# A change to a kernel

A Trainium2 kernel in raw Bass. Each change is traced through the code before it is run; then its result is given, and at the end why.

## The inputs

The reference program's inputs, by name, type and shape:

~~~text
x: float32 [4, 1024, 256]
ctx_1024: float32 [4, 77, 256]
L0_xattn_Wq: float32 [256, 1024]
L0_xattn_bq: float32 [1024]
L0_xattn_Wk: float32 [256, 1024]
L0_xattn_bk: float32 [1024]
L0_xattn_Wv: float32 [256, 1024]
L0_xattn_bv: float32 [1024]
L0_xattn_Wo: float32 [1024, 256]
L0_xattn_bo: float32 [256]
L0_xattn_gamma: float32 [256]
L0_xattn_beta: float32 [256]
L0_ffn_Wg: float32 [256, 32]
L0_ffn_W1: float32 [32, 256, 128]
L0_ffn_W2: float32 [32, 128, 256]
L0_ffn_W3: float32 [32, 256, 128]
L0_ffn_Ws1: float32 [256, 256]
L0_ffn_Ws2: float32 [256, 256]
L0_ffn_Ws3: float32 [256, 256]
~~~

## The kernel

This version passes the check below. Parts that the changes do not touch are left out, as marked.

~~~python
from contextlib import ExitStack
import concourse.bass as bass
from concourse import mybir
F32 = mybir.dt.float32
BF16 = mybir.dt.bfloat16
I32 = mybir.dt.int32
U32 = mybir.dt.uint32
ALU = mybir.AluOpType
ACT = mybir.ActivationFunctionType
AX = mybir.AxisListType.X
P = 128
BANK = 512
RSQRT_SEED = 0x5F3759DF
NEWTON = 3
RSQRT_OPS = 3 + 3 * NEWTON
def attention_moe_kernel(nc, x, ctx, Wq, bq, Wk, bk, Wv, bv, Wo, bo, gamma, beta,
                         Wg, W1, W2, W3, Ws1, Ws2, Ws3, out):
    B, S, D = x.shape
    SK = ctx.shape[1]
    HD = Wq.shape[1]
    DH = 64
    NH = HD // DH
    E, _, H = W1.shape
    HS = Ws1.shape[1]
    TOPK = 4
    EPS_LN, EPS_ATT = 1e-5, 1e-3
    T = B * S
    KC = D // P
    HP = HD // P
    HK = NH * SK
    CK = (HK + P - 1) // P
    HKP = CK * P
    BK = B * SK
    HB = BANK // SK
    SB = -(-NH // HB)
    TG = 4
    GT = TG * P
    NT = T // P
    NG = NT // TG
    CAP = 4 * T * TOPK // E
    REG = CAP + P
    DUMMY = E * REG
    TRASH = DUMMY + P
    ROW = D + 2 * E
    Y_AT, W_AT = D, D + E
    NX = 8
    BLOCKS = -(-((T * TOPK + E * (P - 1)) // P) // NX) * NX
    LAG = 3
    TURNS = BLOCKS // NX
    YPAIRS = TOPK * T
    YROWS = YPAIRS + 2 * E * P
    EW = 3 * D
    EARLY = 5
    MID = NG // 2
    RING = 4
# ... lines 56 to 58 left out
    lists = nc.dram_tensor("expert_lists", [TRASH + P, ROW], F32, kind="Internal").ap()
    xn2T_d = nc.dram_tensor("xn2T_d", [NG, P, KC * GT], F32, kind="Internal").ap()
    x2_d = nc.dram_tensor("x2_d", [T, D], F32, kind="Internal").ap()
    y_d = nc.dram_tensor("y_d", [YROWS, D], F32, kind="Internal").ap()
    with ExitStack() as stack:
        def sb(name, shape, dt=F32, scope=stack):
            return scope.enter_context(nc.sbuf_tensor(name, shape, dt))
        def sem(name):
            return stack.enter_context(nc.semaphore(name))
# ... lines 68 to 70 left out
        AVO = KC * HK + CK * D
        avo = big[:, a_at:a_at + B * AVO].rearrange("p (b n) -> p b n", b=B)
        A = avo[:, :, 0:KC * HK].rearrange("p b (k n) -> p k b n", k=KC)
        VO = avo[:, :, KC * HK:AVO].rearrange("p b (c n) -> p b c n", c=CK)
        MIDDLE = (a_at + (B - 1) * AVO) // EW
# ... lines 76 to 79 left out
        before = sb("before", [P, P], BF16)
# ... lines 81 to 99 left out
        before_sum = sb("before_sum", [P, 2, E], BF16)
# ... lines 101 to 106 left out
        NB = 3 * HP + KC
# ... lines 108 to 169 left out
        gsum = sb("gsum", [P, E], scope=p1)
        pos = sb("pos", [P, TG, E], scope=p1)
# ... lines 172 to 197 left out
        psum = stack.enter_context(nc.psum_tensor("psum", [P, 8 * BANK], F32))
        def bank(i, n=1):
            return psum[:, i * BANK:(i + n) * BANK]
# ... lines 201 to 230 left out
        def wait(eng, name, n):
            if not isinstance(n, int) or n > 0:
                eng.wait_ge(s[name] if isinstance(name, str) else name, n)
        def counter(eng, name, first, by):
            due = eng.alloc_register(f"due_{name}")
            eng.reg_mov(due, first)
            def wait_due(n):
                if isinstance(n, int):
                    wait(eng, name, n)
                else:
                    eng.wait_ge(s[name], due)
                    eng.reg_add(due, due, by)
            return wait_due
        def ago(j, p, d):
            return j + (p - d) // 2, (p - d) % 2
        def live(j, p):
            return not isinstance(j, int) or 0 <= 2 * j + p < NG
        def tile_ago(j, p, t, d):
            return (*ago(j, p, -((t - d) // TG)), (t - d) % TG)
        def num(j, p, t=None):
            return j * 2 + p if t is None else j * (2 * TG) + (p * TG + t)
        def wrap(n, size):
            return n % size
        def phase1(eng, step):
            for g in range(2):
                for t in range(TG):
                    step(0, g, t)
            with eng.Fori(1, NG // 2) as j:
                for p in range(2):
                    for t in range(TG):
                        step(j, p, t)
        def drain(step, first, last):
            for n in range(first, last + 1):
                step(NG // 2, n // TG, n % TG)
        def turns(eng, stages, order, load_turn=None):
            def turn(i, qs, skip):
                of_turn = load_turn(i) if load_turn else None
                for q in qs:
                    for lag in order:
                        if not skip(q, lag):
                            stages[lag](i + (q - lag) // NX, (q - lag) % NX, of_turn and of_turn(q, lag))
            turn(0, range(NX), lambda q, lag: q < lag)
            with eng.Fori(1, TURNS) as i:
                turn(i, range(NX), lambda q, lag: False)
            turn(TURNS, range(LAG), lambda q, lag: q >= lag)
        def table(eng, name, row, n, max_val):
            regs = [eng.alloc_register(f"{name}{k}") for k in range(n)]
            def load_turn(i):
                eng.reg_load(regs, tab[row:row + 1, bass.ds(i * NX, n)])
                values = [eng.snap(r, min_val=0, max_val=max_val) for r in regs]
                return lambda q, lag: values[q - lag + LAG] if q - lag + LAG < n else None
# ... lines 282 to 302 left out
        def p0_bank(q):
            return bank(number[q] % 8)
        def phase0_over(eng):
            eng.wait_ge(s["ln1_ready"], 1)
            eng.wait_ge(s["p0_act"], len(moved_by["act"]))
            eng.wait_ge(s["p0_dve"], len(moved_by["dve"]))
# ... lines 309 to 355 left out
            def step(j, p, t):
                jn, pn = ago(j, p, -1)
                if live(j, p):
                    wait(sp, "xn_ready", num(j, p, t) + 1)
                    load_x(jn, pn, t)
                if live(j, p):
                    sp.dma_start(y_d[bass.ds(num(j, p, t) * GT, GT), :].rearrange("(p r) d -> p r d", p=P),
                                 zero[:, :].unsqueeze(1).to_broadcast([P, TG, D])).then_inc(s["zeroed"], 16)
                if t == 2 and live(j, p):
                    wait(sp, "x2_ready", num(*ago(j, p, 1)) * TG)
                    sp.dma_start(xres[:, p, :, :], xt[bass.ds(num(j, p) * GT, GT), :]
                                 .rearrange("(t p) d -> p t d", p=P)).then_inc(ld_xres[p], 16)
                if t == 3 and live(*ago(j, p, 1)):
                    jh, ph = ago(j, p, 1)
                    wait(sp, "x2_ready", (num(jh, ph) + 1) * TG)
                    sp.dma_start(x2_d[bass.ds(num(jh, ph) * GT, GT), :].rearrange("(t p) d -> p t d", p=P),
                                 x2[:, ph, :, :]).then_inc(x2_stored[ph], 16)
                if t == 1 and live(*ago(j, p, 2)):
                    jh, ph = ago(j, p, 2)
                    wait(sp, "xn2T_sbuf", (num(jh, ph) + 1) * 2)
                    sp.dma_start(xn2T_d[bass.ds(num(jh, ph), 1), :, :].rearrange("o p n -> (o p) n"),
                                 xn2T[:, :, :].rearrange("p k n -> p (k n)")).then_inc(s["xn2T_stored"], 16)
# ... lines 378 to 435 left out
            def load_turn(i, of_turn):
                for q in range(NX):
                    wait(sp, "xbT_psum", (i - 1) * NX + (q + 1))
                    wait(sp, "yrow_ready", (i - 1) * NX + (q + 1))
                    wait(sp, "eh_ready", (i - 1) * NX + (q + 1))
                    sp.dma_start(xblk[:, q, :], lists[bass.ds(of_turn(q, 0), P), :]).then_inc(ld_x[q], 16)
# ... lines 442 to 478 left out
        def _(pool):
# ... lines 480 to 508 left out
            pool.affine_select(out=upto[:, :, :], in_=upto[:, :, :], compare_op=ALU.is_ge, fill=0.0, base=0,
                               pattern=[[1, E], [-1, E]], channel_multiplier=0).then_inc(s["upto_ready"], 1)
            pool.wait_ge(s["ld_bc"], 32)
            slots_due = counter(pool, "slot_ready", 1, 1)
            def step(j, p, t):
                if live(j, p):
                    wait(pool, "inverted", num(j, p, t) + 1)
                    e3 = sm[:, t % 2, 0:HK].rearrange("p (h k) -> p h k", h=NH)
                    pool.tensor_tensor(e3, e3, sinv[:, t % 2, :].unsqueeze(2).to_broadcast([P, NH, SK]), ALU.mult
                                       ).then_inc(s["probs_ready"], 1)
                if t == 0 and live(*ago(j, p, 1)):
                    jh, ph = ago(j, p, 1)
                    wait(pool, ld_xres[ph], (jh + 1) * 16)
                    pool.tensor_tensor(xres[:, ph, :, :], xres[:, ph, :, :],
                                       beta_b[:, :].unsqueeze(1).to_broadcast([P, TG, D]), ALU.add
                                       ).then_inc(s["xb_ready"], 1)
                if t >= 2 and live(*ago(j, p, 2)):
                    jh, ph = ago(j, p, 2)
                    if t == 2:
                        wait(pool, "rows_ready", (num(jh, ph) + 1) * TG)
                        wait(pool, "rows_of_y_ready", num(jh, ph) + 1)
                        wait(pool, "weights_ready", num(jh, ph) + 1)
                        slots_due(num(jh, ph) + 1)
                    for tt in ((0, 1) if t == 2 else (2, 3)):
                        for k in range(TOPK):
                            pool.indirect_dma_start(
                                out=lists, out_offset=bass.IndirectOffsetOnAxis(ap=slot[:, ph, tt, k:k + 1], axis=0),
                                in_=rows[:, ph, tt, :], in_offset=None).then_inc(lists_ready[ph], 16)
            phase1(pool, step)
            drain(step, 0, 2 * TG - 1)
            pool.wait_ge(s["zeroed"], 16 * NT)
            outputs_due = counter(pool, "eo_ready", NX + 1, 1)
            def scatter_block(i, q):
                wait(pool, "yrow_ready", i * NX + (q + 1))
                outputs_due(i * NX + (q + 1))
                pool.indirect_dma_start(
                    out=y_d, out_offset=bass.IndirectOffsetOnAxis(ap=yrow[:, q:q + 1], axis=0),
                    in_=eo[:, q, :], in_offset=None).then_inc(scattered[q], 16)
# ... lines 547 to 551 left out
        def p0_copy(eng, dst, src, bias=None):
# ... lines 553 to 585 left out
        def _(act):
# ... lines 587 to 593 left out
            def norm_x(j, p, t):
                wait(act, "ln1g_ready", num(j, p) + 1)
                wait(act, "res_ready", num(j, p, t) + (1 - TG))
                wait(act, ld_xin[t], (num(j, p) + 1) * 16)
                nc.scalar.activation(xn[:, t, :], xin[:, t, :], ACT.Identity, scale=ln1g[:, p, t, 0:1],
                                     bias=ln1g[:, p, t, 1:2]).then_inc(s["xn_ready"], 1)
            def move_xnT(j, p, t):
                wait(act, "scores_psum", (num(j, p, t) - 1) * SB)
                wait(act, "xt_psum", num(j, p, t) + 1)
                nc.scalar.activation(xnT[:, t % 2, :, :].rearrange("p k n -> p (k n)"), pt_ps[:, HKP:HKP + D], ACT.Copy
                                     ).then_inc(s["xnT_sbuf"], 1)
            def move_xn2T(jh, ph, half):
                g = num(jh, ph)
                wait(act, "xn2T_stored", g * 16)
                wait(act, "xn2T_psum", g * 2 + (half + 1))
                nc.scalar.activation(xn2T[:, :, half * 2 * P:(half + 1) * 2 * P],
                                     m_ps.rearrange("p (k n) -> p k n", k=KC), ACT.Copy).then_inc(s["xn2T_sbuf"], 1)
# ... lines 611 to 615 left out
            def step(j, p, t):
                jh, ph = ago(j, p, 1)
                j2, p2 = ago(j, p, 2)
                if t == 1 and live(j2, p2):
                    wait(act, "slot_e_ready", num(j2, p2))
                    wait(act, "prefix_psum", num(j2, p2) + 1)
                    nc.scalar.activation(pos[:, :, :].rearrange("p t e -> p (t e)"), m_ps[:, 0:TG * E], ACT.Copy
                                         ).then_inc(s["pos_sbuf"], 1)
                if t == 3 and live(jh, ph):
                    move_xn2T(jh, ph, 0)
                jn, pn, tn = tile_ago(j, p, t, -1)
                if live(j, p) and live(jn, pn):
                    move_xnT(jn, pn, tn)
                if t == 0 and live(j2, p2):
                    wait(act, "lshifted", num(j2, p2) + 1)
                    nc.scalar.activation(lexp[:, :, :], lexp[:, :, :], ACT.Exp).then_inc(s["lexped"], 1)
                if live(j, p):
                    n = num(j, p, t)
                    wait(act, "inverted", n - 1)
                    wait(act, "pt_psum", (n - 1) * 3)
                    for h in range(NH):
                        if h % HB == 0:
                            wait(act, "nmax_ready", n * 2 + (1 if h < 2 * HB else 2))
                        last = nc.scalar.activation(sm[:, t % 2, h * SK:(h + 1) * SK], head_scores(h, h + 1), ACT.Exp,
                                                    bias=nmax[:, t % 2, h:h + 1], accum_out=ssum[:, t % 2, h:h + 1])
                        if h % HB == HB - 1 or h == NH - 1:
                            last.then_inc(s["exped"], 1)
                if t == 3 and live(jh, ph):
                    move_xn2T(jh, ph, 1)
                jm, pm, tm = tile_ago(j, p, t, 1)
                if live(jm, pm):
                    m = num(jm, pm, tm)
                    for c in range(0, CK, 4):
                        wait(act, "out_psum", m - 1)
                        wait(act, "pt_psum", m * 3 + (c // 4 + 1))
                        k = min(4, CK - c)
                        nc.scalar.activation(pT[:, tm % 2, c:c + k, :].rearrange("p c n -> p (c n)"),
                                             pt_ps[:, c * P:(c + k) * P], ACT.Copy).then_inc(s["pT_sbuf"], 1)
                jx, px, tx = tile_ago(j, p, t, -2)
                if live(jx, px):
                    norm_x(jx, px, tx)
                if t == 3 and live(jh, ph):
                    wait(act, "lshifted", num(jh, ph))
                    wait(act, "logits_psum", num(jh, ph) + 1)
                    nc.scalar.activation(logits[:, :, :].rearrange("p t e -> p (t e)"), m_ps[:, 0:TG * E], ACT.Copy
                                         ).then_inc(s["logits_sbuf"], 1)
                if t == 2 and live(jh, ph):
                    for tt in range(TG):
                        wait(act, lists_ready[ph], jh * (16 * TG * TOPK))
                        wait(act, "nmr3_ready", num(jh, ph) + 1)
                        nc.scalar.activation(rows[:, ph, tt, 0:D], x2[:, ph, tt, :], ACT.Identity,
                                             scale=nw3[:, 2, tt:tt + 1], bias=nmr3[:, tt:tt + 1]
                                             ).then_inc(s["rows_ready"], 1)
            phase1(act, step)
            drain(step, 0, 1)
            def shared_silu(g, c):
                wait(act, "s_gated", (g - 1) * 2 + (c + 1))
                wait(act, "s_psum", g * 2 + (c + 1))
                nc.scalar.activation((sg if g < MID else sg_end)[:, c, :], bank(c), ACT.Silu).then_inc(s["s_silu"], 1)
            act.wait_ge(s["pt_psum"], NT * 3)
            shared_silu(0, 0)
            shared_silu(0, 1)
            drain(step, 2, TG)
            shared_silu(1, 0)
            drain(step, TG + 1, 2 * TG - 1)
            shared_silu(1, 1)
            for g in range(2, MID):
                for c in range(KC):
# ... lines 684 to 698 left out
        def rsqrt(dve, name, base, var, eps, w):
            def after(i):
                dve.wait_ge(s[name], base + i)
            nc.vector.tensor_scalar(w[:, 0, :], var, eps, None, ALU.add).then_inc(s[name], 1)
            after(1)
            nc.vector.tensor_scalar(w[:, 1, :].bitcast(I32), w[:, 0, :].bitcast(I32), 1, None, ALU.logical_shift_right
                                    ).then_inc(s[name], 1)
            after(2)
            nc.vector.tensor_scalar(w[:, 2, :].bitcast(I32), w[:, 1, :].bitcast(I32), -1.0, float(RSQRT_SEED),
                                    ALU.mult, ALU.add).then_inc(s[name], 1)
            for k in range(NEWTON):
                after(3 + 3 * k)
                nc.vector.tensor_tensor(w[:, 3, :], w[:, 2, :], w[:, 2, :], ALU.mult).then_inc(s[name], 1)
                after(4 + 3 * k)
                nc.vector.scalar_tensor_tensor(w[:, 1, :], w[:, 3, :], -0.5, w[:, 0, :], ALU.mult, ALU.mult
                                               ).then_inc(s[name], 1)
                after(5 + 3 * k)
                nc.vector.scalar_tensor_tensor(w[:, 2, :], w[:, 1, :], 1.5, w[:, 2, :], ALU.add, ALU.mult
                                               ).then_inc(s[name], 1)
        @block.vector
        def _(dve):
# ... lines 720 to 765 left out
            def group_ln1(j, p):
                wait(dve, "xn_ready", (num(j, p) - 1) * TG)
                nc.vector.tensor_scalar(ln1g[:, p, :, :], ln1[:, bass.ds(wrap(num(j, p), NG) * TG, TG), :], 1.0, None, ALU.mult
                                        ).then_inc(s["ln1g_ready"], 1)
            dve.wait_ge(s["ln1_ready"], 1)
            group_ln1(0, 0)
            phase0_over(dve)
            nc.vector.memset(sm[:, :, HK:HKP], 0.0).then_inc(s["pad_ready"], 1)
            res_stats_due = counter(dve, "res_stats", 2 * TG, TG)
            x2_stats_due = counter(dve, "x2_stats", 2 * TG, TG)
            probs_due = counter(dve, "prob_ready", 1, 1)
            tops_due = counter(dve, "top_ready", TG, TG)
            def second_norm(jh, ph):
                g = num(jh, ph)
                res_stats_due((g + 1) * TG)
                for t in range(TG):
                    nc.vector.bn_aggr(mv2[:, t, :], st2[:, t, :]).then_inc(s["mv2_ready"], 1)
                for t in range(TG):
                    wait(dve, "mv2_ready", g * TG + (t + 1))
                    wait(dve, "x2_ready", (g - 1) * TG + (t + 1))
                    nc.vector.scalar_tensor_tensor(scaled[:, t, :], res[:, t, :], mv2[:, t, 0:1], gamma_b[:, :],
                                                   ALU.subtract, ALU.mult).then_inc(s["scaled_ready"], 1)
                rsqrt(dve, "ln2_step", g * RSQRT_OPS, mv2[:, :, 1], EPS_ATT, nw2)
            def third_norm(jh, ph):
                g = num(jh, ph)
                wait(dve, "xb_ready", g + 1)
                wait(dve, "ln2_step", (g + 1) * RSQRT_OPS)
                for t in range(TG):
                    wait(dve, "scaled_ready", g * TG + (t + 1))
                    wait(dve, x2_stored[ph], jh * 16)
                    wait(dve, "rows_ready", (g - 1) * TG)
                    nc.vector.scalar_tensor_tensor(x2[:, ph, t, :], scaled[:, t, :], nw2[:, 2, t:t + 1],
                                                   xres[:, ph, t, :], ALU.mult, ALU.add).then_inc(s["x2_ready"], 1)
                for t in range(TG):
                    wait(dve, "x2_ready", g * TG + (t + 1))
                    nc.vector.bn_stats(st3[:, t, :], x2[:, ph, t, :]).then_inc(s["x2_stats"], 1)
                x2_stats_due((g + 1) * TG)
                for t in range(TG):
                    nc.vector.bn_aggr(mv3[:, t, :], st3[:, t, :]).then_inc(s["mv3_ready"], 1)
                wait(dve, "rows_ready", g * TG)
                wait(dve, "mv3_ready", (g + 1) * TG)
                rsqrt(dve, "ln3_step", g * RSQRT_OPS, mv3[:, :, 1], EPS_LN, nw3)
                wait(dve, "ln3_step", (g + 1) * RSQRT_OPS)
                nc.vector.scalar_tensor_tensor(nmr3[:, :], mv3[:, :, 0], -1.0, nw3[:, 2, :], ALU.mult, ALU.mult
                                               ).then_inc(s["nmr3_ready"], 1)
            def over_e(a):
                return a.unsqueeze(2).to_broadcast([P, TG, E])
            def shift_logits(jh, ph):
                g = num(jh, ph)
                wait(dve, "logits_sbuf", g + 1)
                nc.vector.tensor_reduce(lmax[:, :], logits[:, :, :], AX, ALU.max).then_inc(s["lmax_ready"], 1)
                wait(dve, "lmax_ready", g + 1)
                nc.vector.tensor_tensor(lexp[:, :, :], logits[:, :, :], over_e(lmax[:, :]), ALU.subtract
                                        ).then_inc(s["lshifted"], 1)
            def choose(jh, ph):
                g = num(jh, ph)
                wait(dve, "lexped", g + 1)
                nc.vector.tensor_reduce(lsum[:, :], lexp[:, :, :], AX, ALU.add).then_inc(s["lsum_ready"], 1)
                wait(dve, "lsum_ready", g + 1)
                nc.vector.reciprocal(linv[:, :], lsum[:, :]).then_inc(s["linv_ready"], 1)
                wait(dve, "linv_ready", g + 1)
                nc.vector.tensor_tensor(prob[:, :, :], lexp[:, :, :], over_e(linv[:, :]), ALU.mult
                                        ).then_inc(s["prob_ready"], 1)
                probs_due(g + 1)
                for t in range(TG):
                    nc.vector.max(top[:, t, :], prob[:, t, :]).then_inc(s["top_ready"], 1)
                tops_due((g + 1) * TG)
                for t in range(TG):
                    nc.vector.max_index(topi[:, t, :], top[:, t, :], prob[:, t, :]).then_inc(s["topi_ready"], 1)
                wait(dve, "topi_ready", (g + 1) * TG)
                nc.vector.tensor_copy(topf[:, :, :], topi[:, :, 0:TOPK]).then_inc(s["topf_ready"], 1)
                wait(dve, "topf_ready", g + 1)
                nc.vector.tensor_tensor(onehot[:, :, :, :].rearrange("p t k e -> p (t k) e"),
                                        iota_e[:, :].unsqueeze(1).to_broadcast([P, TG * TOPK, E]),
                                        topf[:, :, :].rearrange("p t k -> p (t k)").unsqueeze(2)
                                        .to_broadcast([P, TG * TOPK, E]), ALU.is_equal).then_inc(s["onehot_ready"], 1)
                wait(dve, "onehot_ready", g + 1)
                with nc.allow_low_precision(reason="sums of at most one 1"):
                    nc.vector.tensor_reduce(mask[:, :, :], onehot[:, :, :, :].rearrange("p t k e -> p t e k"), AX,
                                            ALU.add).then_inc(s["mask_ready"], 1)
                wait(dve, "mask_ready", g + 1)
                nc.vector.tensor_reduce(gsum[:, :], mask[:, :, :].rearrange("p t e -> p e t"), AX, ALU.add
                                        ).then_inc(s["gsum_ready"], 1)
                wait(dve, "pair_ready", g)
                nc.vector.tensor_tensor(pairs_e[:, :, :, :].rearrange("p t k e -> p (t k) e"),
                                        onehot[:, :, :, :].rearrange("p t k e -> p (t k) e"),
                                        pair[:, :, :].rearrange("p t k -> p (t k)").unsqueeze(2)
                                        .to_broadcast([P, TG * TOPK, E]), ALU.mult).then_inc(s["pairs_e_ready"], 1)
                wait(dve, "prefix_psum", g)
                wait(dve, "gsum_ready", g + 1)
                nc.vector.tensor_tensor(before_sum[:, 1 - ph, :], before_sum[:, ph, :], gsum[:, :], ALU.add
                                        ).then_inc(s["earlier_ready"], 1)
                wait(dve, "pairs_e_ready", g + 1)
                nc.vector.tensor_scalar(pair[:, :, :], pair[:, :, :], float(GT), None, ALU.add).then_inc(s["pair_ready"], 1)
                wait(dve, lists_ready[ph], jh * (16 * TG * TOPK))
                with nc.allow_low_precision(reason="whole numbers, sums of one of them and zeros"):
                    nc.vector.tensor_reduce(rows[:, ph, :, Y_AT:W_AT].bitcast(I32),
                                            pairs_e[:, :, :, :].rearrange("p t k e -> p t e k"), AX, ALU.add
                                            ).then_inc(s["rows_of_y_ready"], 1)
                nc.vector.tensor_tensor(rows[:, ph, :, W_AT:ROW], prob[:, :, :], mask[:, :, :], ALU.mult
                                        ).then_inc(s["weights_ready"], 1)
            def place(jh, ph):
                g = num(jh, ph)
                wait(dve, "pos_sbuf", g + 1)
                nc.vector.tensor_scalar(valid[:, :, :], pos[:, :, :], float(CAP), None, ALU.is_lt
                                        ).then_inc(s["valid_ready"], 1)
                nc.vector.tensor_tensor(base_e[:, :, :], pos[:, :, :],
                                        region[:, :].unsqueeze(1).to_broadcast([P, TG, E]), ALU.add
                                        ).then_inc(s["base_ready"], 1)
                wait(dve, "base_ready", g + 1)
                nc.vector.tensor_tensor(slot_e[:, :, :], base_e[:, :, :], valid[:, :, :], ALU.mult
                                        ).then_inc(s["slot_e_ready"], 1)
                wait(dve, "slot_e_ready", g + 1)
                nc.vector.tensor_tensor(picked[:, :, :, :], onehot[:, :, :, :],
                                        slot_e[:, :, :].unsqueeze(2).to_broadcast([P, TG, TOPK, E]), ALU.mult
                                        ).then_inc(s["picked_ready"], 1)
                wait(dve, "picked_ready", g + 1)
                nc.vector.tensor_reduce(slotf[:, :, :], picked[:, :, :, :], AX, ALU.add).then_inc(s["slotf_ready"], 1)
                wait(dve, "slotf_ready", g + 1)
                nc.vector.tensor_scalar(slot[:, ph, :, :], slotf[:, :, :], trash_p[:, 0:1], None, ALU.add
                                        ).then_inc(s["slot_ready"], 1)
            def step(j, p, t):
                n = num(j, p, t)
                heads = "p (h k) -> p h k"
                if t == 0 and live(*ago(j, p, 2)):
                    shift_logits(*ago(j, p, 2))
                if live(j, p):
                    wait(dve, "exped", (n - 1) * SB)
                    for i, (h0, h1) in enumerate(((0, 2 * HB), (2 * HB, NH))):
                        wait(dve, "scores_psum", n * SB + 2 + i)
                        sc = (scores_ps[:, 0:2 * BANK].rearrange("p (b n) -> p b n", b=2)[:, :, 0:HB * SK]
                              .rearrange("p b (h k) -> p b h k", h=HB) if i == 0 else
                              head_scores(h0, h1).rearrange(heads, h=h1 - h0))
                        mx = nmax[:, t % 2, h0:h1]
                        nc.vector.tensor_reduce(mx.rearrange("p (b h) -> p b h", b=2) if i == 0 else mx, sc, AX, ALU.max,
                                                negate=True).then_inc(s["nmax_ready"], 1)
                if t == 1 and live(*ago(j, p, -1)) and live(j, p):
                    group_ln1(*ago(j, p, -1))
                if t == 0 and live(*ago(j, p, 2)):
                    choose(*ago(j, p, 2))
                if t == 1 and live(*ago(j, p, 2)):
                    place(*ago(j, p, 2))
                if t == 2 and live(*ago(j, p, 1)):
                    third_norm(*ago(j, p, 1))
                jm, pm, tm = tile_ago(j, p, t, 2)
                if live(jm, pm):
                    m = num(jm, pm, tm)
                    wait(dve, "scaled_ready", m + 1 - TG)
                    wait(dve, "out_psum", m + 1)
                    nc.vector.tensor_tensor(res[:, tm, :], o_ps[:, 0:D], xn[:, tm, :], ALU.add
                                            ).then_inc(s["res_ready"], 1)
                    wait(dve, "res_ready", m + 1)
                    nc.vector.bn_stats(st2[:, tm, :], res[:, tm, :]).then_inc(s["res_stats"], 1)
                if t == 1 and live(*ago(j, p, 1)):
                    second_norm(*ago(j, p, 1))
                if live(j, p):
                    wait(dve, "probs_ready", n - 1)
                    wait(dve, "exped", (n + 1) * SB)
                    nc.vector.reciprocal(sinv[:, t % 2, :], ssum[:, t % 2, :]).then_inc(s["inverted"], 1)
            phase1(dve, step)
            drain(step, 0, 2)
            def shared_gate(g, c):
                wait(dve, "z_psum", g * 2)
                wait(dve, "s_silu", g * 2 + (c + 1))
                sg_in, sh_out = (sg, sh) if g < MID else (sg_end, sh_end)
                nc.vector.tensor_tensor(sh_out[:, c, :], sg_in[:, c, :], bank(2 + c), ALU.mult).then_inc(s["s_gated"], 1)
            def add_shared(g):
                if g < MID:
                    wait(dve, ld_x2g[g % 2], g // 2 * 16 + 16)
                for half in range(2):
                    wait(dve, "z_psum", g * 2 + (half + 1))
                    to = x2g[g % 2][:, 2 * half:2 * half + 2, :] if g < MID else base[:, g * TG + 2 * half:g * TG + 2 * half + 2, :]
                    to = to.rearrange("p t d -> p (t d)")
                    nc.vector.tensor_tensor(to, to, bank(4 + half), ALU.add).then_inc(s["z_added"], 1)
            dve.wait_ge(s["pt_psum"], NT * 3)
            shared_gate(0, 0)
            shared_gate(0, 1)
            drain(step, 3, TG)
            shared_gate(1, 0)
            add_shared(0)
            drain(step, TG + 1, 2 * TG - 1)
            tab_ops = [0]
            def tab_op(ins):
                ins.then_inc(s["tab_step"], 1)
                tab_ops[0] += 1
                dve.wait_ge(s["tab_step"], tab_ops[0])
# ... lines 952 to 1036 left out
        def _(pe):
            mm = nc.tensor.matmul
            def transpose(out, in_):
                n = in_.shape[0]
                return nc.tensor.transpose(out, in_, ident[0:n, 0:n])
# ... lines 1042 to 1098 left out
            def batch(j, p):
                return j
            def step(j, p, t):
# ... lines 1102 to 1115 left out
                def transpose_rows(jr, pr, half):
                    for tt in range(2):
                        for k in range(KC):
                            last = transpose(m_ps[:, (k * 2 + tt) * P:(k * 2 + tt + 1) * P],
                                             rows[:, pr, half * 2 + tt, k * P:(k + 1) * P])
                    last.then_inc(s["xn2T_psum"], 1)
                if t == 1 and live(j2, p2):
                    wait(pe, "earlier_ready", num(j2, p2))
                    wait(pe, "logits_sbuf", num(j2, p2) + 1)
                    wait(pe, "mask_ready", num(j2, p2) + 1)
                    for tt in range(TG):
                        counts = m_ps[:, tt * E:(tt + 1) * E]
                        mm(counts, before[:, :], mask[:, tt, :], start=True, stop=False)
                        for earlier in range(tt):
                            mm(counts, onesb[:, :], mask[:, earlier, :], start=False, stop=False)
                        last = mm(counts, onesb[:, :], before_sum[:, p2, :], start=False, stop=True)
                    last.then_inc(s["prefix_psum"], 1)
                if t == 3 and live(jh, ph):
                    wait(pe, "pos_sbuf", num(jh, ph))
                    wait(pe, "rows_ready", num(jh, ph) * TG + 2)
                    transpose_rows(jh, ph, 0)
                jm, pm, tm = tile_ago(j, p, t, 1)
                jn, pn, tn = tile_ago(j, p, t, -1)
                if live(jn, pn) and live(j, p):
# ... lines 1140 to 1148 left out
                        last = mm(o_ps[:, 0:D], pT[:, to % 2, c, :], VO[:, bass.ds(batch(jo, po), 1), c, :],
                                  start=c == 0, stop=c == CK - 1)
                    last.then_inc(s["out_psum"], 1)
                if t == 3 and live(jh, ph):
                    wait(pe, "xn2T_sbuf", num(jh, ph) * 2 + 1)
                    wait(pe, "rows_ready", num(jh, ph) * TG + 4)
                    transpose_rows(jh, ph, 1)
                if live(jm, pm):
                    m = num(jm, pm, tm)
                    wait(pe, "pT_sbuf", m * 3)
                    wait(pe, "xnT_sbuf", min(m + 3, NT + 1) if isinstance(m, int) else m + 3)
                    wait(pe, "probs_ready", m + 1)
                    for c in range(CK):
                        last = transpose(pt_ps[:, c * P:(c + 1) * P], sm[:, tm % 2, c * P:(c + 1) * P])
                        if c % 4 == 3 or c == CK - 1:
                            last.then_inc(s["pt_psum"], 1)
                if t == 3 and live(jh, ph):
                    wait(pe, "xn2T_sbuf", num(jh, ph) * 2 + 2)
                    for tt in range(TG):
                        for k in range(KC):
                            last = mm(m_ps[:, tt * E:(tt + 1) * E], xn2T[:, k, tt * P:(tt + 1) * P], wg[:, k, :],
                                      start=k == 0, stop=k == KC - 1)
                    last.then_inc(s["logits_psum"], 1)
            phase1(pe, step)
            drain(step, 0, 1)
# ... lines 1174 to 1176 left out
            def s_up(g, c):
                if g < MID:
                    wait(pe, ld_xg[g % 2], g // 2 * 16 + 16)
                else:
                    wait(pe, ld_xg_end, 16 * (NG - MID))
                wait(pe, "s_gated", (g - 1) * 2 + (c + 1))
                xT = xg[:, g % 2, :, :] if g < MID else xg_end[g - MID]
                for n in range(2):
                    for k in range(KC):
                        last = mm(bank(2 * n + c), ws13[:, k, n * HS + c * P:n * HS + (c + 1) * P], xT[:, k, :],
                                  start=k == 0, stop=k == KC - 1)
                last.then_inc(s["s_psum"], 1)
            def s_down(g):
                wait(pe, "s_gated", g * 2 + 2)
                hT = sh if g < MID else sh_end
                for t in range(TG):
                    if t % 2 == 0:
                        wait(pe, "z_added", (g - 1) * 2 + (t // 2 + 1))
                    for c in range(KC):
                        last = mm(bank(4 + t // 2)[:, t % 2 * D:(t % 2 + 1) * D], hT[:, c, t * P:(t + 1) * P],
                                  ws2[:, c, :], start=c == 0, stop=c == KC - 1)
                    if t % 2:
                        last.then_inc(s["z_psum"], 1)
            s_up(0, 0)
            s_up(0, 1)
            drain(step, 2, TG - 1)
            s_up(1, 0)
            s_down(0)
            drain(step, TG, 2 * TG - 1)
            pe.wait_ge(s["earlier_ready"], NG)
            pe.wait_ge(s["pos_sbuf"], NG)
            mm(m_ps[:, 0:E], onesb[:, :], before_sum[:, NG % 2, :], start=True, stop=True).then_inc(s["count_psum"], 1)
            s_up(1, 1)
            s_up(2, 0)
# ... lines 1211 to 1261 left out
TAB_OPS = 21
_INS = ["x", "ctx_1024"] + ["L0_xattn_" + n for n in ("Wq", "bq", "Wk", "bk", "Wv", "bv", "Wo", "bo", "gamma", "beta")] \
    + ["L0_ffn_" + n for n in ("Wg", "W1", "W2", "W3", "Ws1", "Ws2", "Ws3")]
def kernel(**inputs):
# ... lines 1266 to 1271 left out
    for name in _INS:
        a = _np.ascontiguousarray(inputs[name])
        arrays[f"in_{name}"] = a
        args.append(nc.dram_tensor(f"in_{name}", a.shape, _mybir.dt.from_np(a.dtype), kind="ExternalInput").ap())
    shape = inputs["x"].shape
    args.append(nc.dram_tensor("out_y", shape, _mybir.dt.float32, kind="ExternalOutput").ap())
# ... lines 1278 to 1281 left out
~~~

## The check

Each version is built for the chip and then run in the instruction-level simulator with its race detector on. The run must end, and the outputs must be finite and agree with the reference within bounds. A version can fail by a data race, a semaphore race, a deadlock, NaN or inf, wrong values, a read of memory that it has not written, or a refusal by the build. The simulator fills memory that was never written with NaN and refuses most reads of bytes that still belong to an earlier tile.

## Change 1, to the kernel above

~~~diff
--- before.py
+++ after.py
@@ -251,17 +251,17 @@
             return j * 2 + p if t is None else j * (2 * TG) + (p * TG + t)
         def wrap(n, size):
             return n % size
-        def phase1(eng, step):
-            for g in range(2):
+        def phase1(eng, step, first=1):
+            for g in range(2 * first):
                 for t in range(TG):
-                    step(0, g, t)
-            with eng.Fori(1, NG // 2) as j:
+                    step(g // 2, g % 2, t)
+            with eng.Fori(first, NG // 2) as j:
                 for p in range(2):
                     for t in range(TG):
                         step(j, p, t)
         def drain(step, first, last):
             for n in range(first, last + 1):
-                step(NG // 2, n // TG, n % TG)
+                step(NG // 2 + n // (2 * TG), n // TG % 2, n % TG)
         def turns(eng, stages, order, load_turn=None):
             def turn(i, qs, skip):
                 of_turn = load_turn(i) if load_turn else None
@@ -509,7 +509,7 @@
             pool.affine_select(out=upto[:, :, :], in_=upto[:, :, :], compare_op=ALU.is_ge, fill=0.0, base=0,
                                pattern=[[1, E], [-1, E]], channel_multiplier=0).then_inc(s["upto_ready"], 1)
             pool.wait_ge(s["ld_bc"], 32)
-            slots_due = counter(pool, "slot_ready", 1, 1)
+            slots_due = counter(pool, "slot_ready", 2, 1)
             def step(j, p, t):
                 if live(j, p):
                     wait(pool, "inverted", num(j, p, t) + 1)
@@ -522,20 +522,20 @@
                     pool.tensor_tensor(xres[:, ph, :, :], xres[:, ph, :, :],
                                        beta_b[:, :].unsqueeze(1).to_broadcast([P, TG, D]), ALU.add
                                        ).then_inc(s["xb_ready"], 1)
-                if t >= 2 and live(*ago(j, p, 2)):
-                    jh, ph = ago(j, p, 2)
-                    if t == 2:
+                if t in (1, 2) and live(*ago(j, p, 3)):
+                    jh, ph = ago(j, p, 3)
+                    if t == 1:
                         wait(pool, "rows_ready", (num(jh, ph) + 1) * TG)
                         wait(pool, "rows_of_y_ready", num(jh, ph) + 1)
                         wait(pool, "weights_ready", num(jh, ph) + 1)
                         slots_due(num(jh, ph) + 1)
-                    for tt in ((0, 1) if t == 2 else (2, 3)):
+                    for tt in ((0, 1) if t == 1 else (2, 3)):
                         for k in range(TOPK):
                             pool.indirect_dma_start(
                                 out=lists, out_offset=bass.IndirectOffsetOnAxis(ap=slot[:, ph, tt, k:k + 1], axis=0),
                                 in_=rows[:, ph, tt, :], in_offset=None).then_inc(lists_ready[ph], 16)
-            phase1(pool, step)
-            drain(step, 0, 2 * TG - 1)
+            phase1(pool, step, 2)
+            drain(step, 0, 2 * TG + 2)
             pool.wait_ge(s["zeroed"], 16 * NT)
             outputs_due = counter(pool, "eo_ready", NX + 1, 1)
             def scatter_block(i, q):
@@ -616,17 +616,17 @@
             def step(j, p, t):
                 jh, ph = ago(j, p, 1)
                 j2, p2 = ago(j, p, 2)
-                if t == 1 and live(j2, p2):
+                if t == 3 and live(j2, p2):
                     wait(act, "slot_e_ready", num(j2, p2))
                     wait(act, "prefix_psum", num(j2, p2) + 1)
                     nc.scalar.activation(pos[:, :, :].rearrange("p t e -> p (t e)"), m_ps[:, 0:TG * E], ACT.Copy
                                          ).then_inc(s["pos_sbuf"], 1)
-                if t == 3 and live(jh, ph):
-                    move_xn2T(jh, ph, 0)
+                if t == 0 and live(j2, p2):
+                    move_xn2T(j2, p2, 0)
                 jn, pn, tn = tile_ago(j, p, t, -1)
                 if live(j, p) and live(jn, pn):
                     move_xnT(jn, pn, tn)
-                if t == 0 and live(j2, p2):
+                if t == 1 and live(j2, p2):
                     wait(act, "lshifted", num(j2, p2) + 1)
                     nc.scalar.activation(lexp[:, :, :], lexp[:, :, :], ACT.Exp).then_inc(s["lexped"], 1)
                 if live(j, p):
@@ -640,8 +640,8 @@
                                                     bias=nmax[:, t % 2, h:h + 1], accum_out=ssum[:, t % 2, h:h + 1])
                         if h % HB == HB - 1 or h == NH - 1:
                             last.then_inc(s["exped"], 1)
-                if t == 3 and live(jh, ph):
-                    move_xn2T(jh, ph, 1)
+                if t == 0 and live(j2, p2):
+                    move_xn2T(j2, p2, 1)
                 jm, pm, tm = tile_ago(j, p, t, 1)
                 if live(jm, pm):
                     m = num(jm, pm, tm)
@@ -654,12 +654,12 @@
                 jx, px, tx = tile_ago(j, p, t, -2)
                 if live(jx, px):
                     norm_x(jx, px, tx)
-                if t == 3 and live(jh, ph):
-                    wait(act, "lshifted", num(jh, ph))
-                    wait(act, "logits_psum", num(jh, ph) + 1)
+                if t == 0 and live(j2, p2):
+                    wait(act, "lshifted", num(j2, p2))
+                    wait(act, "logits_psum", num(j2, p2) + 1)
                     nc.scalar.activation(logits[:, :, :].rearrange("p t e -> p (t e)"), m_ps[:, 0:TG * E], ACT.Copy
                                          ).then_inc(s["logits_sbuf"], 1)
-                if t == 2 and live(jh, ph):
+                if t == 3 and live(jh, ph):
                     for tt in range(TG):
                         wait(act, lists_ready[ph], jh * (16 * TG * TOPK))
                         wait(act, "nmr3_ready", num(jh, ph) + 1)
@@ -675,9 +675,9 @@
             act.wait_ge(s["pt_psum"], NT * 3)
             shared_silu(0, 0)
             shared_silu(0, 1)
-            drain(step, 2, TG)
+            drain(step, 2, TG + 1)
             shared_silu(1, 0)
-            drain(step, TG + 1, 2 * TG - 1)
+            drain(step, TG + 2, 2 * TG - 1)
             shared_silu(1, 1)
             for g in range(2, MID):
                 for c in range(KC):
@@ -771,10 +771,10 @@
             group_ln1(0, 0)
             phase0_over(dve)
             nc.vector.memset(sm[:, :, HK:HKP], 0.0).then_inc(s["pad_ready"], 1)
-            res_stats_due = counter(dve, "res_stats", 2 * TG, TG)
-            x2_stats_due = counter(dve, "x2_stats", 2 * TG, TG)
-            probs_due = counter(dve, "prob_ready", 1, 1)
-            tops_due = counter(dve, "top_ready", TG, TG)
+            res_stats_due = counter(dve, "res_stats", 4 * TG, TG)
+            x2_stats_due = counter(dve, "x2_stats", 4 * TG, TG)
+            probs_due = counter(dve, "prob_ready", 3, 1)
+            tops_due = counter(dve, "top_ready", 3 * TG, TG)
             def second_norm(jh, ph):
                 g = num(jh, ph)
                 res_stats_due((g + 1) * TG)
@@ -785,8 +785,11 @@
                     wait(dve, "x2_ready", (g - 1) * TG + (t + 1))
                     nc.vector.scalar_tensor_tensor(scaled[:, t, :], res[:, t, :], mv2[:, t, 0:1], gamma_b[:, :],
                                                    ALU.subtract, ALU.mult).then_inc(s["scaled_ready"], 1)
+            def second_scale(jh, ph):
+                g = num(jh, ph)
+                wait(dve, "mv2_ready", (g + 1) * TG)
                 rsqrt(dve, "ln2_step", g * RSQRT_OPS, mv2[:, :, 1], EPS_ATT, nw2)
-            def third_norm(jh, ph):
+            def residual(jh, ph):
                 g = num(jh, ph)
                 wait(dve, "xb_ready", g + 1)
                 wait(dve, "ln2_step", (g + 1) * RSQRT_OPS)
@@ -796,12 +799,16 @@
                     wait(dve, "rows_ready", (g - 1) * TG)
                     nc.vector.scalar_tensor_tensor(x2[:, ph, t, :], scaled[:, t, :], nw2[:, 2, t:t + 1],
                                                    xres[:, ph, t, :], ALU.mult, ALU.add).then_inc(s["x2_ready"], 1)
+            def third_norm(jh, ph):
+                g = num(jh, ph)
                 for t in range(TG):
                     wait(dve, "x2_ready", g * TG + (t + 1))
                     nc.vector.bn_stats(st3[:, t, :], x2[:, ph, t, :]).then_inc(s["x2_stats"], 1)
                 x2_stats_due((g + 1) * TG)
                 for t in range(TG):
                     nc.vector.bn_aggr(mv3[:, t, :], st3[:, t, :]).then_inc(s["mv3_ready"], 1)
+            def third_scale(jh, ph):
+                g = num(jh, ph)
                 wait(dve, "rows_ready", g * TG)
                 wait(dve, "mv3_ready", (g + 1) * TG)
                 rsqrt(dve, "ln3_step", g * RSQRT_OPS, mv3[:, :, 1], EPS_LN, nw3)
@@ -832,6 +839,8 @@
                 tops_due((g + 1) * TG)
                 for t in range(TG):
                     nc.vector.max_index(topi[:, t, :], top[:, t, :], prob[:, t, :]).then_inc(s["topi_ready"], 1)
+            def mark(jh, ph):
+                g = num(jh, ph)
                 wait(dve, "topi_ready", (g + 1) * TG)
                 nc.vector.tensor_copy(topf[:, :, :], topi[:, :, 0:TOPK]).then_inc(s["topf_ready"], 1)
                 wait(dve, "topf_ready", g + 1)
@@ -844,17 +853,19 @@
                     nc.vector.tensor_reduce(mask[:, :, :], onehot[:, :, :, :].rearrange("p t k e -> p t e k"), AX,
                                             ALU.add).then_inc(s["mask_ready"], 1)
                 wait(dve, "mask_ready", g + 1)
+                wait(dve, "prefix_psum", g)
                 nc.vector.tensor_reduce(gsum[:, :], mask[:, :, :].rearrange("p t e -> p e t"), AX, ALU.add
                                         ).then_inc(s["gsum_ready"], 1)
+                wait(dve, "gsum_ready", g + 1)
+                nc.vector.tensor_tensor(before_sum[:, 1 - ph, :], before_sum[:, ph, :], gsum[:, :], ALU.add
+                                        ).then_inc(s["earlier_ready"], 1)
+            def label(jh, ph):
+                g = num(jh, ph)
                 wait(dve, "pair_ready", g)
                 nc.vector.tensor_tensor(pairs_e[:, :, :, :].rearrange("p t k e -> p (t k) e"),
                                         onehot[:, :, :, :].rearrange("p t k e -> p (t k) e"),
                                         pair[:, :, :].rearrange("p t k -> p (t k)").unsqueeze(2)
                                         .to_broadcast([P, TG * TOPK, E]), ALU.mult).then_inc(s["pairs_e_ready"], 1)
-                wait(dve, "prefix_psum", g)
-                wait(dve, "gsum_ready", g + 1)
-                nc.vector.tensor_tensor(before_sum[:, 1 - ph, :], before_sum[:, ph, :], gsum[:, :], ALU.add
-                                        ).then_inc(s["earlier_ready"], 1)
                 wait(dve, "pairs_e_ready", g + 1)
                 nc.vector.tensor_scalar(pair[:, :, :], pair[:, :, :], float(GT), None, ALU.add).then_inc(s["pair_ready"], 1)
                 wait(dve, lists_ready[ph], jh * (16 * TG * TOPK))
@@ -887,8 +898,9 @@
             def step(j, p, t):
                 n = num(j, p, t)
                 heads = "p (h k) -> p h k"
-                if t == 0 and live(*ago(j, p, 2)):
-                    shift_logits(*ago(j, p, 2))
+                g1, g2, g3 = (ago(j, p, d) for d in (1, 2, 3))
+                if t == 1 and live(*g2):
+                    shift_logits(*g2)
                 if live(j, p):
                     wait(dve, "exped", (n - 1) * SB)
                     for i, (h0, h1) in enumerate(((0, 2 * HB), (2 * HB, NH))):
@@ -899,14 +911,17 @@
                         mx = nmax[:, t % 2, h0:h1]
                         nc.vector.tensor_reduce(mx.rearrange("p (b h) -> p b h", b=2) if i == 0 else mx, sc, AX, ALU.max,
                                                 negate=True).then_inc(s["nmax_ready"], 1)
+                if t == 0 and live(*g3):
+                    place(*g3)
                 if t == 1 and live(*ago(j, p, -1)) and live(j, p):
                     group_ln1(*ago(j, p, -1))
-                if t == 0 and live(*ago(j, p, 2)):
-                    choose(*ago(j, p, 2))
-                if t == 1 and live(*ago(j, p, 2)):
-                    place(*ago(j, p, 2))
-                if t == 2 and live(*ago(j, p, 1)):
-                    third_norm(*ago(j, p, 1))
+                if t == 1 and live(*g2):
+                    choose(*g2)
+                if t == 2 and live(*g1):
+                    second_scale(*g1)
+                    residual(*g1)
+                if t == 3 and live(*g1):
+                    third_scale(*g1)
                 jm, pm, tm = tile_ago(j, p, t, 2)
                 if live(jm, pm):
                     m = num(jm, pm, tm)
@@ -916,13 +931,19 @@
                                             ).then_inc(s["res_ready"], 1)
                     wait(dve, "res_ready", m + 1)
                     nc.vector.bn_stats(st2[:, tm, :], res[:, tm, :]).then_inc(s["res_stats"], 1)
-                if t == 1 and live(*ago(j, p, 1)):
-                    second_norm(*ago(j, p, 1))
                 if live(j, p):
                     wait(dve, "probs_ready", n - 1)
                     wait(dve, "exped", (n + 1) * SB)
                     nc.vector.reciprocal(sinv[:, t % 2, :], ssum[:, t % 2, :]).then_inc(s["inverted"], 1)
-            phase1(dve, step)
+                if t == 1 and live(*g2):
+                    mark(*g2)
+                if t == 1 and live(*g1):
+                    second_norm(*g1)
+                if t == 2 and live(*g1):
+                    third_norm(*g1)
+                if t == 3 and live(*g2):
+                    label(*g2)
+            phase1(dve, step, 2)
             drain(step, 0, 2)
             def shared_gate(g, c):
                 wait(dve, "z_psum", g * 2)
@@ -940,10 +961,10 @@
             dve.wait_ge(s["pt_psum"], NT * 3)
             shared_gate(0, 0)
             shared_gate(0, 1)
-            drain(step, 3, TG)
+            drain(step, 3, TG + 1)
             shared_gate(1, 0)
             add_shared(0)
-            drain(step, TG + 1, 2 * TG - 1)
+            drain(step, TG + 2, 2 * TG)
             tab_ops = [0]
             def tab_op(ins):
                 ins.then_inc(s["tab_step"], 1)
@@ -1119,7 +1140,7 @@
                             last = transpose(m_ps[:, (k * 2 + tt) * P:(k * 2 + tt + 1) * P],
                                              rows[:, pr, half * 2 + tt, k * P:(k + 1) * P])
                     last.then_inc(s["xn2T_psum"], 1)
-                if t == 1 and live(j2, p2):
+                if t == 2 and live(j2, p2):
                     wait(pe, "earlier_ready", num(j2, p2))
                     wait(pe, "logits_sbuf", num(j2, p2) + 1)
                     wait(pe, "mask_ready", num(j2, p2) + 1)
@@ -1130,10 +1151,10 @@
                             mm(counts, onesb[:, :], mask[:, earlier, :], start=False, stop=False)
                         last = mm(counts, onesb[:, :], before_sum[:, p2, :], start=False, stop=True)
                     last.then_inc(s["prefix_psum"], 1)
-                if t == 3 and live(jh, ph):
-                    wait(pe, "pos_sbuf", num(jh, ph))
-                    wait(pe, "rows_ready", num(jh, ph) * TG + 2)
-                    transpose_rows(jh, ph, 0)
+                if t == 0 and live(j2, p2):
+                    wait(pe, "pos_sbuf", num(j2, p2))
+                    wait(pe, "rows_ready", num(j2, p2) * TG + 2)
+                    transpose_rows(j2, p2, 0)
                 jm, pm, tm = tile_ago(j, p, t, 1)
                 jn, pn, tn = tile_ago(j, p, t, -1)
                 if live(jn, pn) and live(j, p):
@@ -1149,10 +1170,10 @@
                         last = mm(o_ps[:, 0:D], pT[:, to % 2, c, :], VO[:, bass.ds(batch(jo, po), 1), c, :],
                                   start=c == 0, stop=c == CK - 1)
                     last.then_inc(s["out_psum"], 1)
-                if t == 3 and live(jh, ph):
-                    wait(pe, "xn2T_sbuf", num(jh, ph) * 2 + 1)
-                    wait(pe, "rows_ready", num(jh, ph) * TG + 4)
-                    transpose_rows(jh, ph, 1)
+                if t == 0 and live(j2, p2):
+                    wait(pe, "xn2T_sbuf", num(j2, p2) * 2 + 1)
+                    wait(pe, "rows_ready", num(j2, p2) * TG + 4)
+                    transpose_rows(j2, p2, 1)
                 if live(jm, pm):
                     m = num(jm, pm, tm)
                     wait(pe, "pT_sbuf", m * 3)
@@ -1162,8 +1183,8 @@
                         last = transpose(pt_ps[:, c * P:(c + 1) * P], sm[:, tm % 2, c * P:(c + 1) * P])
                         if c % 4 == 3 or c == CK - 1:
                             last.then_inc(s["pt_psum"], 1)
-                if t == 3 and live(jh, ph):
-                    wait(pe, "xn2T_sbuf", num(jh, ph) * 2 + 2)
+                if t == 0 and live(j2, p2):
+                    wait(pe, "xn2T_sbuf", num(j2, p2) * 2 + 2)
                     for tt in range(TG):
                         for k in range(KC):
                             last = mm(m_ps[:, tt * E:(tt + 1) * E], xn2T[:, k, tt * P:(tt + 1) * P], wg[:, k, :],
@@ -1199,10 +1220,10 @@
                         last.then_inc(s["z_psum"], 1)
             s_up(0, 0)
             s_up(0, 1)
-            drain(step, 2, TG - 1)
+            drain(step, 2, TG)
             s_up(1, 0)
             s_down(0)
-            drain(step, TG, 2 * TG - 1)
+            drain(step, TG + 1, 2 * TG - 1)
             pe.wait_ge(s["earlier_ready"], NG)
             pe.wait_ge(s["pos_sbuf"], NG)
             mm(m_ps[:, 0:E], onesb[:, :], before_sum[:, NG % 2, :], start=True, stop=True).then_inc(s["count_psum"], 1)
~~~

### Trace

1. Diff in order.
- `phase1` takes `first`: it peels `2*first` groups and starts `Fori` there. `drain` now reaches group NG+2.
- Pool: `slot_ready` register starts at 2. Scatters of `lists` move from (g+2, t=2,3) to (g+3, t=1,2). Drain runs to 2*TG+2.
- Act: `pos` copy moves to (g+2,3), `move_xn2T` and the logits copy to (g+2,0), Exp of `lexp` to (g+2,1), `rows` to (g+1,3). The drain is split at TG+1.
- DVE: four register starts change. `second_norm`, `third_norm` and `choose` are split into `second_scale`, `residual`, `third_scale`, `mark`, `label`. The `before_sum` update moves up and `place` goes to (g+3,0). Drain runs to 2*TG.
- PE: prefix moves to (g+2,2), transposes and logits to (g+2,0). The drain is split at TG.

2. Do the registers match the first loop trip? With first=2 the loop starts at group 4.
- `second_norm` handles g=3 there and needs (3+1)*4=16 = `4 * TG`. `x2_stats` is the same.
- `choose` handles g=2 and needs 3 and 12, which are `3` and `3 * TG`.
- Pool handles g=1 and needs 2.
- Peeled trips use integers: group 3 on Pool gives `ago(1,1,3)` = (0,0), live. Groups 0 to 2 give negative numbers, not live.
- Act and PE keep first=1; at group 2 `ago(...,2)` is group 0. All agree.

3. Is the last group finished? With last group NG-1:
- DVE n=8 is (NG/2+1,0,0), and `ago 3` gives (NG/2-1,1) = NG-1, so the last `place` runs.
- Pool n=9 and n=10 scatter it.
- Act n=3 writes its rows, n=4 moves xn2T, n=7 copies `pos`.
- PE n=4 transposes and n=6 counts. No stage is lost.

4. `m_ps`: can PE overwrite it before Act reads?
- Group g: transposes at (g+2,0) wait `pos_sbuf` ≥ g, the previous group's copy at (g+1,3).
- Half 1 waits `xn2T_sbuf` ≥ 2g+1, and the logits matmuls wait 2g+2.
- Prefix waits `logits_sbuf` ≥ g+1, and the next transposes wait `pos_sbuf` ≥ g+1.
- Each PE write is behind the reader's completion, so PE does not overwrite it before Act reads.

5. `mask` and `before_sum`: the `mask` write in `mark(g)` precedes `wait(dve, "prefix_psum", g)`. Can PE still be reading group g-1's mask? `place(g-1)` ran on DVE at (g+2,0) with `wait(dve, "pos_sbuf", g + 1)` for its own number, thus count g. That copy followed prefix g-1, so the mask readers are done. `before_sum[:, 1 - ph, :]` was read by prefix g-1, and the moved `prefix_psum` wait now stands before gsum and the update. Prefix g reads slot `p2`, needs marks 0..g-1, and waits `earlier_ready` ≥ g. The final count reads NG%2, which the last mark wrote, under `earlier_ready` ≥ NG.

6. `onehot` and `prob` live longer, and `slot` is written later. `mark(g)` writes `onehot` at (g+2,1); `label(g)` reads at (g+2,3); `place(g)` reads at (g+3,0) and waits `picked_ready`; `mark(g+1)` comes after that. `prob` is read by `label(g)` at (g+2,3), before `choose(g+1)` at (g+3,1), whose earlier waits on later DVE increments stand between. `slot[:, ph]` was read by the scatters of g-2. `label(g)` waits `lists_ready[ph]` ≥ jh*256, which covers them, before `place(g)` writes.

7. `rows[:, ph]`: Act writes group g at (g+1,3) after `lists_ready[ph]` ≥ jh*256, so group g-2 has left. Its scatters issue at Pool (g+1,1) and (g+1,2); `place(g-2)` is at DVE (g+1,0), so nothing circular arises. Pool reads rows only after `rows_ready`, `rows_of_y_ready`, `weights_ready` and its slot count. Could increments of group g+2 satisfy a wait meant for g on that semaphore? Pool issues g+2 only after Act and DVE have passed their waits for it, so no. The Trainium skill's DMA page warns that only the full count means all data landed; multiples of 256 respect that.

8. The layer norms:
- `second_norm(g)` is at the end of (g+1,1), after `res` of tile (g,3).
- `second_scale` adds `mv2_ready` ≥ (g+1)*TG before `rsqrt`. The skill's VectorE page says the per-instruction drain does not make a same-engine read-after-write safe, so a wait on `mv2_ready` matters; `second_norm(g)` already waits for this count, and the wait here repeats it.
- `residual` waits `ln2_step`, `scaled_ready`, `x2_stored` and `rows_ready` (g-1)*TG. `third_norm` waits `x2_ready`.
- `third_scale` keeps `rows_ready` ≥ g*TG before `nw3` is replaced, and Act waits `nmr3_ready`.
- `res` for tile (g+1,0) at (g+1,2) waits `scaled_ready`, which was raised earlier in DVE order.

9. Does the new order form a cycle?
- (g+2,0): PE transposes need Act rows from the step before; Act half 0, next xnT move, exps, half 1 and logits pair with PE's order as they did within one step.
- (g+2,1): DVE `shift_logits` needs Act's logits copy of step 0. Act Exp needs `lshifted`, raised before DVE's maxima. DVE `choose` needs `lexped`, given at the front of Act's step. `mark` follows `sinv`.
- (g+2,2): PE prefix needs `mark` of DVE step 1, and DVE step 1 needs only earlier PE work and PE step 1.
- (g+2,3): Act `pos` needs PE step 2. SP at (g+2,1) needs Act step 0, and Act's `xn2T_stored` ≥ 16g comes from SP at (g+1,1). None closes.

10. The drain with the shared expert:
- PE runs n=2..4, `s_up(1,0)`, `s_down(0)`, n=5..7. Act runs silu(0), n=2..5, silu(1,0), n=6,7. DVE runs n≤2, gate(0), n=3..5, gate(1,0), add, n=6..8.
- PE n=4 needs Act n=3 and n=4. Act n=3 needs PE n=2 and DVE n=3.
- DVE n=5 needs Act n=4 and n=5. Act silu(1,0) needs `s_psum` 3, after PE n=4.
- DVE gate(1,0) needs that silu and `z_psum` 2 from `s_down(0)`, which needs only `s_gated` 2.
- PE n=6 needs mark at DVE n=5. Act n=7 needs PE n=6 and `slot_e_ready` NG-1 from DVE n=4. DVE n=8 needs `pos_sbuf` NG. The chain runs out.

11. Left-out lines: `phase1_over`, the bank assignments and SP's later loads are not shown, so whether memory of `p1` is reused too early after the later `place` and scatter cannot be judged. Nothing printed contradicts it.

12. Forecast. No fault was met. The riskiest new access is the `mask` rewrite in `mark` against PE's prefix, closed by `wait(dve, "pos_sbuf", g + 1)` in the preceding `place`. The remaining doubt lies in the hidden hand-over to phase 2. The version is expected to pass.

Verdict before the run: it passes the check (chance of passing: 77 in 100).

### Result

The version passed the check. It also gave the right result on a Trainium2 chip.

## Why change 1 passed

A near version read memory that it had not written, or went out of bounds:

~~~text
RuntimeError: Attempt to read data for sbuf tensor pos (id: 91) accessed memory that's potentially conflicting with
  - st1 (line 65, 
~~~

From that version to this one:

~~~diff
--- before.py
+++ after.py
@@ -252,9 +252,9 @@
         def wrap(n, size):
             return n % size
-        def phase1(eng, step):
-            for g in range(2):
+        def phase1(eng, step, first=1):
+            for g in range(2 * first):
                 for t in range(TG):
-                    step(0, g, t)
-            with eng.Fori(1, NG // 2) as j:
+                    step(g // 2, g % 2, t)
+            with eng.Fori(first, NG // 2) as j:
                 for p in range(2):
                     for t in range(TG):
@@ -510,5 +510,5 @@
                                pattern=[[1, E], [-1, E]], channel_multiplier=0).then_inc(s["upto_ready"], 1)
             pool.wait_ge(s["ld_bc"], 32)
-            slots_due = counter(pool, "slot_ready", 1, 1)
+            slots_due = counter(pool, "slot_ready", 2, 1)
             def step(j, p, t):
                 if live(j, p):
@@ -535,5 +535,5 @@
                                 out=lists, out_offset=bass.IndirectOffsetOnAxis(ap=slot[:, ph, tt, k:k + 1], axis=0),
                                 in_=rows[:, ph, tt, :], in_offset=None).then_inc(lists_ready[ph], 16)
-            phase1(pool, step)
+            phase1(pool, step, 2)
             drain(step, 0, 2 * TG + 2)
             pool.wait_ge(s["zeroed"], 16 * NT)
@@ -772,8 +772,8 @@
             phase0_over(dve)
             nc.vector.memset(sm[:, :, HK:HKP], 0.0).then_inc(s["pad_ready"], 1)
-            res_stats_due = counter(dve, "res_stats", 2 * TG, TG)
-            x2_stats_due = counter(dve, "x2_stats", 2 * TG, TG)
-            probs_due = counter(dve, "prob_ready", 1, 1)
-            tops_due = counter(dve, "top_ready", TG, TG)
+            res_stats_due = counter(dve, "res_stats", 4 * TG, TG)
+            x2_stats_due = counter(dve, "x2_stats", 4 * TG, TG)
+            probs_due = counter(dve, "prob_ready", 3, 1)
+            tops_due = counter(dve, "top_ready", 3 * TG, TG)
             def second_norm(jh, ph):
                 g = num(jh, ph)
@@ -944,5 +944,5 @@
                 if t == 3 and live(*g2):
                     label(*g2)
-            phase1(dve, step)
+            phase1(dve, step, 2)
             drain(step, 0, 2)
             def shared_gate(g, c):
~~~

The delicate place is `place(*g3)` in the DVE step, with `ago(j, p, 3)`. `live` returns true whenever `j` is not an integer, so inside `Fori` nothing filters a negative group. At the loop's first trip with p = 0, `ago` gives (j - 2, 1), which is group 2j - 3.

The near version started the loop at 1, where that is group -1. `place` then waited for `pos_sbuf` to reach 0, which holds at once, and read `pos` at group 2, step 0. Act's first `pos` copy, for group 0, comes only at group 2, step 3. The message fits: a read of `pos` met bytes conflicting with `st1`. The message is cut off, so `place` as the reader is likely rather than named.

`phase1(dve, step, 2)` with `eng.Fori(first, NG // 2)` closes it. Groups 0 to 3 are peeled with integers, `live` rejects group -1, and the first loop trip gives group 1. `phase1(pool, step, 2)` does the same for Pool's scatters, also at distance 3. The rule comes from the code; the message confirms the breach.

The trace in hindsight. The forecast was right. Step 2 decided it: it found the peeled groups filtered by integers and the loop starting at group 4. It did not say that `live` passes every register index, so it left out why a loop start of 1 would read group -1. Step 12 named the `mask` rewrite as riskiest instead; its closing line holds on recount. Steps 3 to 10 recount correctly. Step 11 rested on left-out lines; the result settles that doubt for the simulator and for the chip run made.

To carry over. When a pipeline stage moves to a greater group distance in a loop whose liveness test accepts any register index, compute the group at the loop's first trip and check that enough trips are peeled to keep it from being negative.
